# A change to a kernel

A Trainium2 kernel in raw Bass. Each change is traced through the code before it is run; then its result is given, and at the end why.

## The inputs

From the reference program:

~~~python
kernel_name = 'mk_vit_tower_d2_tok_img768_r4_accd10'
~~~

The reference program's inputs, by name, type and shape:

~~~text
x: float32 [4, 3, 224, 224]
L0_tok_conv_w: float32 [192, 3, 4, 4]
L0_tok_conv_b: float32 [192]
L0_tok_k_w: float32 [96, 192]
L0_tok_k_b: float32 [96]
L0_tok_v_w: float32 [96, 192]
L0_tok_v_b: float32 [96]
L0_tok_q_w: float32 [96, 192]
L0_tok_q_b: float32 [96]
L0_tok_proj_w: float32 [192, 96]
L0_tok_proj_b: float32 [192]
L0_attn_Wq: float32 [192, 64]
L0_attn_Wk: float32 [192, 64]
L0_attn_Wv: float32 [192, 192]
L0_attn_Wf: float32 [192, 64]
L0_attn_bf: float32 [64]
L0_attn_Wo: float32 [192, 192]
L0_attn_gamma: float32 [192]
L0_attn_beta: float32 [192]
L0_ffn_w1: float32 [192, 96]
L0_ffn_b1: float32 [96]
L0_ffn_w2: float32 [96, 8]
L0_ffn_b2: float32 [8]
L0_ffn_down_w: float32 [8, 192, 256]
L0_ffn_down_b: float32 [8, 256]
L0_ffn_up_w: float32 [8, 256, 192]
L0_ffn_gamma: float32 [192]
L0_ffn_beta: float32 [192]
L1_attn_w_qkv: float32 [576, 192]
L1_attn_w_proj: float32 [192, 192]
L1_attn_b_proj: float32 [192]
L1_ffn_w_in: float32 [1024, 192]
L1_ffn_g_in: float32 [192]
L1_ffn_w_out: float32 [192, 512]
L1_ffn_g_out: float32 [512]
~~~

## The kernel

This version passes the check below. Parts that the changes do not touch are left out, as marked.

~~~python
from contextlib import ExitStack
import concourse.bass as bass
from concourse import mybir
F32 = mybir.dt.float32
F32R = mybir.dt.float32r
BF16 = mybir.dt.bfloat16
U32 = mybir.dt.uint32
I32 = mybir.dt.int32
ACT = mybir.ActivationFunctionType
ALU = mybir.AluOpType
AX = mybir.AxisListType
B = 4
TOK = 3136
D = 192
KC = 96
T = 112
TPI = TOK // T
NT = B * TPI
CH = 448
TPC = CH // T
CPI = TOK // CH
NC = B * CPI
X1 = 49
# ... lines 24 to 33 stand in the diff
REGION = TOK * B + CH
NTILE = 2 * TOK * B // CH + E - 1
ROWS = E * REGION + (E - 1) * CH
def allocator(nc, ctx, held=None):
    def sb(name, shape, dt=F32):
        return ctx.enter_context(nc.sbuf_tensor(name, shape, dt))
    def ps(name, shape, dt=F32):
        return ctx.enter_context(nc.psum_tensor(name, shape, dt))
    def sem(name):
        s = ctx.enter_context(nc.semaphore(name))
        if held is not None:
            held.append(s)
        return s
    return sb, ps, sem
def mixer_phase(nc, ins, h, bns, eye, held):
    with ExitStack() as ctx:
        sb, ps, sem = allocator(nc, ctx, held)
        conv = sb("conv", [KC, 2, X1])
        wqkv = sb("wqkv", [KC, 3, 2, 96])
        bqkv = sb("bqkv", [1, 3, 96])
        projT = sb("projT", [96, D + 1])
# ... lines 55 to 72 stand in the diff
        rden = sb("rden", [T, TPC, 1])
        pscore = [ps(f"pscore{i}", [128, 2, 512]) for i in range(2)]
        ppre = [ps(f"ppre{i}", [T, 512]) for i in range(2)]
# ... lines 76 to 82 stand in the diff
        folded = sem("folded")
        y_mm = sem("y_mm")
        y_out = sem("y_out")
        pre_mm = sem("pre_mm")
        pre_max = sem("pre_max")
        max_ready = sem("max_ready")
        shift_mm = sem("shift_mm")
        y_shifted = sem("y_shifted")
        scores = sem("scores")
        exped = sem("exped")
        pv = sem("pv")
        o_out = sem("o_out")
        proj_mm = sem("proj_mm")
        proj_out = sem("proj_out")
# ... lines 97 to 102 stand in the diff
            sp.dma_start(conv[:], ins["conv"]).then_inc(w_in, 16)
            sp.dma_start(wqkv[:], ins["wqkv"]).then_inc(w_in, 16)
            sp.dma_start(bqkv[:], ins["bqkv"]).then_inc(w_in, 16)
            sp.dma_start(projT[:], ins["projT"]).then_inc(w_in, 16)
            sp.dma_start(projb[:], ins["projb"]).then_inc(w_in, 16)
# ... lines 108 to 138 stand in the diff
                for j in range(SLOTS):
                    act.wait_ge(scores, g * SLOTS + j + 1)
                    if j >= 3:
                        act.wait_ge(pv, g * SLOTS + j - 2)
                    elif j == 0 and not (isinstance(g, int) and g == 0):
                        act.wait_ge(pv, g * SLOTS)
                    if j < SLOTS - 1:
                        nc.scalar.activation(prob[j % 3][:, :, :], pscore[j % 2][:, :, 0:CH],
                                             ACT.Exp).then_inc(exped, 1)
# ... lines 148 to 155 stand in the diff
                slots(g)
        @block.tensor
        def _(pe):
            pe.wait_ge(w_in, 16 * 7)
            for i in range(3):
                for c in range(2):
                    pe.matmul(pmisc[0:96, i * 64:i * 64 + X1], wqkv[:, i, c, :], conv[:, c, :],
                              start=(c == 0), stop=False)
                pe.matmul(pmisc[0:96, i * 64:i * 64 + X1], bqkv[:, i, :], e48[:, 0:X1],
                          start=False, stop=True).then_inc(fold_mm, 1)
            pe.wait_ge(folded, 5)
            pe.matmul(ppre[0][0:X1, 0:XS], wT[:, 0, 0:X1], wT[:, 1, 0:XS], start=True, stop=True).then_inc(fold_mm, 1)
            pe.matmul(pout[:, 0:D + 1], wT[:, 2, :], projT[:], start=True, stop=False)
# ... lines 169 to 211 stand in the diff
                    pe.wait_ge(o_out, g)
                if j < SLOTS - 1:
                    for i in range(2):
                        mm = pe.matmul(pout[i * LO:(i + 1) * LO, 0:CH], xkey[b % 2][:, 2 * j + i, :],
                                       prob[j % 3][:, i, :], start=(j == 0), stop=(i == 1 and j == SLOTS - 2),
                                       tile_position=(0, i * LO))
                else:
                    mm = pe.matmul(pout[0:LO, 0:CH], xkey[b % 2][:, 2 * j, :], prob[j % 3][:, 0, :],
                                   start=False, stop=True, tile_position=(0, 0))
                mm.then_inc(pv, 1)
            def project(g, r):
                for i in range(2):
                    q = 2 * r + i
# ... lines 225 to 273 stand in the diff
            project(NC - 1, 1)
        @block.vector
# ... lines 276 to 282 stand in the diff
            nc.vector.tensor_copy(wT[:, 1:3, 0:X1],
                                  pmisc[0:96, 64:192].rearrange("p (i c) -> p i c", i=2)[:, :, 0:X1]).then_inc(folded, 1)
            nc.vector.tensor_copy(wT[:, 1, LO:XS], pmisc[0:96, 64:64 + X1]).then_inc(folded, 1)
            nc.vector.tensor_copy(wT[:, 2, LO:XS], pmisc[0:96, 128:128 + X1]).then_inc(folded, 1)
            dve.wait_ge(fold_mm, 5)
            nc.vector.tensor_copy(A2[0:X1, :], ppre[0][0:X1, 0:XS]).then_inc(folded, 1)
# ... lines 289 to 312 stand in the diff
                    dve.wait_ge(scores, g * SLOTS)
# ... lines 314 to 322 stand in the diff
                nc.vector.reciprocal(rden[:, 2 * r:2 * r + 2, :], two[:, :, D:D + 1]).then_inc(proj_rden, 1)
                dve.wait_ge(proj_rden, 2 * g + r + 1)
                for i in range(2):
                    nc.vector.tensor_scalar(h[:, g * TPC + 2 * r + i, :], two[:, i, 0:D], rden[:, 2 * r + i, :], None,
                                            ALU.mult).then_inc(proj_out, 1)
# ... lines 328 to 343 stand in the diff
                    take_projected(g - 1, 0)
# ... lines 345 to 358 stand in the diff
            dve.wait_ge(proj_out, 4 * NC)
            take_stats(NC - 1)
def inverse_root(nc, dve, link, out, var, root, t):
    link(nc.vector.reciprocal(root, root))
    link(nc.vector.tensor_tensor(t, root, root, ALU.mult))
    link(nc.vector.tensor_tensor(t, t, var, ALU.mult))
    link(nc.vector.tensor_scalar(t, t, -0.5, 1.5, ALU.mult, ALU.add))
    return nc.vector.tensor_tensor(out, root, t, ALU.mult)
def finish_stats(nc, name, bns, mean, rstd, vtok, eps, held=(), own=None):
    with ExitStack() as ctx:
        sb, ps, sem = allocator(nc, ctx, own)
# ... lines 370 to 372 left out
        done = sem(f"stats_{name}")
        ready = sem(f"var_{name}_ready")
        rooted = sem(f"root_{name}_ready")
        block = ctx.enter_context(nc.Block())
        if held:
            @block.sync
# ... lines 379 to 381 left out
        @block.scalar
# ... lines 383 to 386 left out
        @block.vector
        def _(dve):
            nc.vector.tensor_tensor(mean[:], bns[:, :, 1], bns[:, :, 4], ALU.add).then_inc(done, 1)
            nc.vector.tensor_tensor(dif[:], bns[:, :, 1], bns[:, :, 4], ALU.subtract).then_inc(done, 1)
            nc.vector.tensor_tensor(var[:], bns[:, :, 2], bns[:, :, 5], ALU.add).then_inc(done, 1)
            dve.wait_ge(done, 3)
            nc.vector.tensor_scalar(mean[:], mean[:], 0.5, None, ALU.mult).then_inc(done, 1)
            nc.vector.scalar_tensor_tensor(dif[:], dif[:], D / 4, dif[:], ALU.mult, ALU.mult).then_inc(done, 1)
            dve.wait_ge(done, 5)
            nc.vector.tensor_tensor(var[:], var[:], dif[:], ALU.add).then_inc(done, 1)
            dve.wait_ge(done, 6)
            nc.vector.tensor_scalar(vtok[:], var[:], 1.0 / D, None, ALU.mult).then_inc(done, 1)
            dve.wait_ge(done, 7)
            nc.vector.tensor_scalar(var[:], vtok[:], eps, None, ALU.add).then_inc(ready, 1)
            count = [7]
            def link(ins):
                count[0] = count[0] + 1
                ins.then_inc(done, 1)
                dve.wait_ge(done, count[0])
# ... lines 406 to 408 left out
def retention_phase(nc, ins, h, bns, mean, rstd, eye, held):
    M = 64
    V1 = D + 1
    with ExitStack() as ctx:
        sb, ps, sem = allocator(nc, ctx, held)
# ... lines 414 to 429 left out
        xT = sb("xT2", [KC, 2, CH])
# ... lines 431 to 458 left out
        S = {n: sem(f"{n}_2") for n in names}
        block = ctx.enter_context(nc.Block())
# ... lines 461 to 473 left out
            def chunk(g, first=False):
                if not first:
                    pool.wait_ge(S["rst_out"], g)
                pool.wait_ge(S["agg_out"], g + 1)
                nc.gpsimd.tensor_tensor(veps[:], agg[:, :, 1], eps5[:], ALU.add).then_inc(S["poolc"], 1)
                pool.wait_ge(S["poolc"], g + 1)
                nc.gpsimd.tensor_tensor(rst[:], veps[:], mhalf[:], ALU.pow).then_inc(S["rst_out"], 1)
# ... lines 481 to 484 left out
        def _(pe):
# ... lines 486 to 501 left out
            def project(g):
                pe.wait_ge(S["xT_out"], g + 1)
                for dst, w, done in ((pff, wff, "ff_mm"), (pqk, wqk, "qk_mm")):
                    for c in range(2):
                        mm = pe.matmul(dst[:, 0:CH], w[:, c, :], xT[:, c, :], start=(c == 0), stop=(c == 1))
                    mm.then_inc(S[done], 1)
# ... lines 508 to 525 left out
            def attend(g, reset, first):
# ... lines 527 to 531 left out
                for q in range(TPC):
# ... lines 533 to 535 left out
                    pe.matmul(pst[:, 0:V1], ktok[:, q, :], vt[:, q, :], start=(reset and q == 0), stop=True,
                              skip_group_check=True).then_inc(S["st_mm"], 1)
                    mm = pe.matmul(num, at[:, q, :], vt[:, q, :], start=True, stop=(reset and q == 0),
                                   skip_group_check=True)
                    if not (reset and q == 0):
                        mm = pe.matmul(num, qt[:, q * T:(q + 1) * T], snap[:, q, :], start=False, stop=True,
                                       skip_group_check=True)
# ... lines 543 to 559 left out
            def chunk(g, reset=False, first=False, last=False):
                weights(g)
                if not last:
                    transpose_x(g + 1)
                attend(g, reset, first)
                if not last:
                    project(g + 1)
                transpose_n(g)
                if not last:
                    values(g + 1)
                wo_out(g, last)
# ... lines 571 to 585 left out
        def _(act):
            nc.scalar.preload_act_table_set("natural_log_exp_and_others")
            act.wait_ge(S["w_ready"], 10)
            def take_n(g):
                act.wait_ge(S["ntr_mm"], g + 1)
                nc.scalar.copy(nT[:, :, :], ptr[:, :, 0:CH]).then_inc(S["nT_out"], 1)
# ... lines 592 to 607 left out
            def chunk(g, last=False):
                act.wait_ge(S["ktr_mm"], g + 1)
                nc.scalar.copy(ktok[:, :, 0:M],
                               pff[0:T, 0:TPC * 128].rearrange("p (q m) -> p q m", q=TPC)[:, :, 0:M]).then_inc(
                    S["ktok_out"], 1)
                for q in range(TPC):
                    act.wait_ge(S["st_mm"], g * TPC + q + 1)
                    nc.scalar.copy(snap[:, (q + 1) % TPC, :], pst[:, 0:V1]).then_inc(S["snap_out"], 1)
                if not last:
                    gate_and_values(g + 1)
                else:
                    take_n(g)
# ... lines 620 to 624 left out
        def _(dve):
# ... lines 626 to 646 left out
            def take_x(g):
                dve.wait_ge(S["xtr_mm"], g + 1)
                nc.vector.tensor_copy(xT[:, :, :], ptr[:, :, 0:CH]).then_inc(S["xT_out"], 1)
# ... lines 650 to 680 left out
            def scan(g, reset, sums=None):
                dve.wait_ge(S["gate_out"], 2 * g + 2)
                nc.vector.tensor_tensor_scan(cum[:], ones[:], gate[:], 0.0 if reset else tail[:],
                                             ALU.mult, ALU.subtract).then_inc(S["dvec"], 1)
# ... lines 685 to 713 left out
            def chunk(g, reset_next=False, first=False, last=False, enter=True):
                if not first:
                    dve.wait_ge(S["h_out"], g)
                dve.wait_ge(S["at_mm"], g + 1)
                nc.vector.tensor_tensor(at[:, :, :], pat[:, 0:CH].rearrange("p (q t) -> p q t", q=TPC),
                                        mask[:, :].unsqueeze(1).broadcast_to([T, TPC, T]), ALU.mult).then_inc(S["at_out"], 1)
                if not last:
                    take_x(g + 1)
                if not first:
                    add_bias(g - 1)
                if enter:
                    normalise(g + 2)
                if not first:
                    dve.wait_ge(S["bias_out"], g)
                    nc.vector.tensor_copy(spare[:], eye[0:T, 0:1])
                    take_stats(g - 1)
                sums_out(g)
                if not last:
                    gate_in(g + 1)
                    elu_in(g + 1)
                sums_stats(g)
                if last:
                    sums_aggr(g)
                else:
                    scan(g + 1, reset_next, g)
                    q_and_k(g + 1)
                add_out(g)
# ... lines 741 to 765 left out
        sb, ps, sem = allocator(nc, ctx)
# ... lines 767 to 783 left out
def route_phase(nc, ins, h, mean, rstd, eye, weights, gate, slot, shift, tile_e, tile_r, rows_in):
    down, uph, upl = weights
    G3 = 3
    with ExitStack() as ctx:
        sb, ps, sem = allocator(nc, ctx)
# ... lines 789 to 793 left out
        before = sb("before3", [T, T])
# ... lines 795 to 813 left out
        run = sb("run3", [T, E])
# ... lines 815 to 819 left out
        more = sb("more3", [T, E, TOK * B // CH])
# ... lines 821 to 835 left out
        S = {n: sem(f"{n}_3") for n in names}
        stage_in = [sem(f"stage{i}_in_3") for i in range(2)]
        scattered = [sem(f"scattered{i}_3") for i in range(G3)]
        block = ctx.enter_context(nc.Block())
# ... lines 840 to 886 left out
            def chunk(g, i, n, first=False, last=False, enter=True):
                if not first:
                    pool.wait_ge(S["begun"], g)
                pool.wait_ge(S["idx_out"], g + 1)
                nc.gpsimd.tensor_tensor(spare[:], ones[:, 0:1], ones[:, 0:1], ALU.mult).then_inc(S["begun"], 1)
                for q in range(TPC):
                    for k in range(2):
                        nc.gpsimd.indirect_dma_start(
                            rows_in, bass.IndirectOffsetOnAxis(ap=idx[i][:, 2 * q + k:2 * q + k + 1], axis=0),
                            xn[i][:, q, :], None).then_inc(scattered[i], 16)
# ... lines 897 to 900 left out
        def _(pe):
# ... lines 902 to 923 left out
            def logits(g):
                pe.wait_ge(S["r1_out"], g + 1)
                for q in range(TPC):
                    mm = pe.matmul(plg[:, q * E:(q + 1) * E], r1[:, q * T:(q + 1) * T], w2[:], start=True, stop=True,
                                   skip_group_check=True)
                mm.then_inc(S["lg_mm"], 1)
            def rank(g):
# ... lines 931 to 933 left out
                pe.matmul(out[:, 1:TPC + 1, :], ones[:], sel[:, 0:1, :].broadcast_to([T, TPC, E]), start=True, stop=False,
                          skip_group_check=True)
                pe.matmul(out[:, 1:TPC, :], before[:], sel[:, 1:TPC, :], start=False, stop=False, skip_group_check=True)
                for q in range(1, TPC):
                    mm = pe.matmul(out[:, q + 1:TPC + 1, :], ones[:],
                                   sel[:, q:q + 1, :].broadcast_to([T, TPC - q, E]), start=False, stop=(q == TPC - 1),
                                   skip_group_check=True)
                mm.then_inc(S["rank_mm"], 1)
            def chunk(g, i, n, first=False, last=False, enter=True):
                if not last:
                    front(g + 1)
                    transposes(xn[(i + 1) % 3])
                rank(g)
                if not last:
                    router(g + 1)
                    logits(g + 1)
# ... lines 950 to 972 left out
            def chunk(g, i, n, first=False, last=False, enter=True):
                if not last:
                    take_x(g + 1)
                    take_r1(g + 1)
                    take_ex(g + 1)
                if first:
                    high(1)
                    high(2)
                if last:
                    high(3)
                    high(4)
# ... lines 984 to 990 left out
        def _(dve):
# ... lines 992 to 1052 left out
            def split_low(n):
# ... lines 1054 to 1059 left out
                else:
                    rows = slice(0, 64 if n == 2 else 128)
                    nc.vector.tensor_tensor(lo[rows], src[rows], hi[rows].bitcast(F32),
                                            ALU.subtract).then_inc(S["split"], 1)
            def chunk(g, i, n, first=False, last=False, enter=True):
                link, count = linker(g)
                choose(g, link)
                if not last:
                    take_low(g + 1)
                gates(g, link)
                places(g, i, link)
                if not last:
                    softmax_head(g + 1)
                if enter:
                    normalise(g + 2, (i + 2) % 3, n + (1 if i else 0))
                if first:
                    split_low(1)
                    split_low(2)
# ... lines 1078 to 1114 left out
def tile_phase(nc, ins, eye, weights, slot, place, shift, tile_e, tile_r, rows_in, rows_out):
    down, uph, upl = weights
    with ExitStack() as ctx:
        sb, ps, sem = allocator(nc, ctx)
# ... lines 1119 to 1131 left out
        py = [ps(f"py3_{i}", [T, 2, 512]) for i in range(2)]
        names = ("w_in", "xtr_mm", "xT_out", "xL_out", "down_mm", "z_out", "zl_out", "up_mm", "y_out", "dvec")
        S = {n: sem(f"{n}_3b") for n in names}
        x_in = [sem(f"x_in{i}_3b") for i in range(2)]
        y_store = [sem(f"y_store{i}_3b") for i in range(2)]
        wd_in = [sem(f"wd_in{i}_3b") for i in range(2)]
        block = ctx.enter_context(nc.Block())
# ... lines 1139 to 1146 left out
        def after(t, n):
            return not isinstance(t, int) or t >= n
        @block.sync
        def _(sp):
            sp.dma_start(downb[:], ins["downb"]).then_inc(S["w_in"], 16)
            def rows(ap, t):
# ... lines 1153 to 1178 left out
        def _(pe):
# ... lines 1180 to 1201 left out
            def up(t, i):
# ... lines 1203 to 1206 left out
                for q in range(TPC):
                    cols = slice(q * T, (q + 1) * T)
                    for m in range(2):
                        for n, (zz, w) in enumerate(((zh, uph), (zl, uph), (zh, upl))):
                            mm = pe.matmul(py[i][:, q // 2, (q % 2) * D:(q % 2 + 1) * D], zz[i][m][:, cols],
                                           w[:, bass.ds(2 * e + m, 1), :], start=(m + n == 0), stop=(m + n == 3),
                                           skip_group_check=True)
# ... lines 1214 to 1269 left out
        def _(dve):
# ... lines 1271 to 1275 left out
            def take_y(t, i, n):
                if not isinstance(t, int) or t >= 2:
                    dve.wait_ge(y_store[i], 16 * n)
                for pair in range(2):
                    dve.wait_ge(S["up_mm"], 2 * t + pair + 1)
                    nc.vector.tensor_copy(yb[i][:, 2 * pair:2 * pair + 2, :].rearrange("p q d -> p (q d)"),
                                          py[i][:, pair, 0:2 * D]).then_inc(S["y_out"], 1)
# ... lines 1283 to 1306 left out
def linear_attention_phase(nc, ins, h, bns, mean, rstd, eye, gate, place, rows_out):
# ... lines 1308 to 1310 left out
    with ExitStack() as ctx:
        sb, ps, sem = allocator(nc, ctx)
# ... lines 1313 to 1339 left out
        xh = sb("xh4", [128, 2, CH], F32R)
        xl = sb("xl4", [128, CH], F32R)
# ... lines 1342 to 1361 left out
        S = {n: sem(f"{n}_4") for n in names}
        gathered = [sem(f"gathered{i}_4") for i in range(2)]
        block = ctx.enter_context(nc.Block())
# ... lines 1365 to 1415 left out
        def _(pe):
# ... lines 1417 to 1450 left out
            def map_out(b, c):
                for r in range(2):
                    n = b * PAIRS + 2 * c + r
                    pe.wait_ge(S["h_out"], n + 1)
                    for i in range(2):
# ... lines 1456 to 1458 left out
                        mm = pe.matmul(dst, xTB[:, ts], wimg[0:RB + 1, 1, :], start=False, stop=True,
                                       skip_group_check=True)
# ... lines 1461 to 1667 left out
                    nc.vector.tensor_copy(wh[:, :, dst], wT[:, :, src]).then_inc(S["split"], 1)
# ... lines 1669 to 1706 left out
def bit_ffn_phase(nc, ins, h, bns, mean, rstd, var, eye, out):
    HID = 512
    MAGIC = 12582912.0
    with ExitStack() as ctx:
        sb, ps, sem = allocator(nc, ctx)
# ... lines 1712 to 1728 left out
        xq = sb("xq5", [T, TPC, D], BF16)
        xT = sb("xT5", [KC, 2, CH], BF16)
# ... lines 1731 to 1755 left out
        S = {n: sem(f"{n}_5") for n in names}
        block = ctx.enter_context(nc.Block())
# ... lines 1758 to 1760 left out
        def _(sp):
# ... lines 1762 to 1764 left out
            def store(g):
                sp.wait_ge(S["o_out"], 2 * g + 2)
                sp.dma_start(out_t[:, bass.ds(g * TPC, TPC), :], ho[:]).then_inc(S["stored"], 16)
# ... lines 1768 to 1771 left out
        def _(pool):
# ... lines 1773 to 1777 left out
            def weigh(g, pair):
                for q in (2 * pair, 2 * pair + 1):
                    if g:
                        pool.wait_ge(S["yr_out"], g)
                    pool.wait_ge(S["y_out"], g * TPC + q + 1)
# ... lines 1783 to 1791 left out
        def _(pe):
# ... lines 1793 to 1806 left out
            def into(g, q):
                if g * TPC + q >= 2:
                    pe.wait_ge(S["y_out"], g * TPC + q - 1)
# ... lines 1810 to 1822 left out
            def enter(g):
# ... lines 1824 to 1826 left out
            def outof(g, pair):
                if 2 * g + pair:
                    pe.wait_ge(S["o_out"], 2 * g + pair)
# ... lines 1830 to 1854 left out
        def _(act):
# ... lines 1856 to 1859 left out
            def take_x(g):
                act.wait_ge(S["xtr_mm"], g + 1)
                nc.scalar.copy(xT[:, :, :], pxt[:, :, :]).then_inc(S["xT_out"], 1)
# ... lines 1863 to 1866 left out
            def squares(g, q):
# ... lines 1868 to 1871 left out
                act.wait_ge(S["y_out"], g * TPC + q + 1)
# ... lines 1873 to 1878 left out
            def take_y(g):
                for half in range(2):
                    act.wait_ge(S["ytr_mm"], 2 * g + half + 1)
                    nc.scalar.copy(yT[:, 2 * half:2 * half + 2, :],
                                   pyt[:, half, 0:2 * CH].rearrange("p (k c) -> p k c", k=2)).then_inc(S["yT_out"], 1)
# ... lines 1884 to 1905 left out
        def _(dve):
# ... lines 1907 to 1912 left out
            def largest_in(g):
                dve.wait_ge(S["xg_out"], g + 1)
                nc.vector.tensor_reduce(am[:], xg[:], AX.X, ALU.max, apply_absolute_value=True).then_inc(S["am_out"], 1)
# ... lines 1916 to 1934 left out
            nc.vector.tensor_reduce(wsum[:, 1:2], wout[:], AX.XY, ALU.add, apply_absolute_value=True).then_inc(S["wc"], 1)
# ... lines 1936 to 1952 left out
            def quant_in(g):
# ... lines 1954 to 1965 left out
                nc.vector.tensor_scalar(xq[:], xr[:], MAGIC, None, ALU.subtract).then_inc(S["xq_out"], 1)
            def gated(g, q):
# ... lines 1968 to 1971 left out
                nc.vector.scalar_tensor_tensor(y[:, q, :], pup[q % 2][0:T], dx[g % 2][:, q:q + 1], sg[q % 2][:],
                                               ALU.mult, ALU.mult).then_inc(S["y_out"], 1)
# ... lines 1974 to 1985 left out
            def quant_y(g):
# ... lines 1987 to 1990 left out
                if g:
                    dve.wait_ge(S["o_out"], 2 * g)
# ... lines 1993 to 2001 left out
            def result(g, pair):
# ... lines 2003 to 2010 left out
                st.then_inc(S["o_out"], 1)
# ... lines 2012 to 2037 left out
        sb, ps, sem = allocator(nc, ctx)
# ... lines 2039 to 2052 left out
def kernel(**inputs):
    import numpy as np
    import concourse.bacc as bacc
    from concourse.bass_utils import run_bass_kernel_spmd as run
    f = {k: np.ascontiguousarray(v) for k, v in inputs.items()}
    lay = {}
    x = f["x"].reshape(B, 3, 56, 4, 56, 4).transpose(0, 1, 3, 5, 2, 4).reshape(B, 48, TOK)
    x1 = np.ones((B, X1, TOK), np.float32)
# ... lines 2061 to 2067 stand in the diff
    conv[:, 48] = f["L0_tok_conv_b"]
    lay["conv"] = conv.reshape(2, KC, X1).transpose(1, 0, 2)
    w = np.stack([f["L0_tok_q_w"].T, f["L0_tok_k_w"].T, f["L0_tok_v_w"].T])
    lay["wqkv"] = w.reshape(3, 2, KC, 96).transpose(2, 0, 1, 3)
    lay["bqkv"] = np.stack([f["L0_tok_q_b"], f["L0_tok_k_b"], f["L0_tok_v_b"]])[None]
    projT = np.zeros((96, D + 1), np.float32)
    projT[:, 0:D] = f["L0_tok_proj_w"].T
    lay["projT"] = projT
    projb = np.ones((1, D + 1), np.float32)
    projb[0, 0:D] = f["L0_tok_proj_b"]
    lay["projb"] = projb
    e48 = np.zeros((1, 128), np.float32)
    e48[0, 48] = e48[0, LO + 48] = 1.0
    lay["e48"] = e48
    lay["eye"] = np.eye(128, dtype=np.float32)
    def pieces(w, n=2):
        return w.reshape(n, w.shape[0] // n, -1).transpose(1, 0, 2)
    lay["wqk"] = pieces(np.concatenate([f["L0_attn_Wq"], f["L0_attn_Wk"]], 1))
    lay["wff"] = pieces(np.concatenate([f["L0_attn_Wf"], f["L0_attn_Wf"]], 1))
    lay["bff"] = np.concatenate([f["L0_attn_bf"], f["L0_attn_bf"]])[:, None]
# ... lines 2088 to 2091 left out
    lay["sgn"] = np.repeat(np.float32([1.0, -1.0]), 64)[:, None]
    lay["mask"] = np.triu(np.ones((T, T), np.float32))
    E = 8
    def parts(w):
        return np.stack([w[0:128], np.concatenate([w[128:D], w[128:D]], 0)], 1)
    lay["w1"] = parts(f["L0_ffn_w1"])
    lay["b1"] = f["L0_ffn_b1"][:, None]
    lay["w2"] = np.concatenate([f["L0_ffn_w2"], f["L0_ffn_b2"][None]], 0)
# ... lines 2100 to 2102 left out
    lay["gam3"] = np.broadcast_to(f["L0_ffn_gamma"], (T, D))
# ... lines 2104 to 2118 left out
    arrays, ins = {}, {}
# ... lines 2120 to 2122 left out
        ins[name] = nc.dram_tensor(f"in_{name}", a.shape, mybir.dt.from_np(a.dtype), kind="ExternalInput").ap()
# ... lines 2124 to 2127 left out
~~~

## The check

Each version is built for the chip and then run in the instruction-level simulator with its race detector on. The run must end, and the outputs must be finite and agree with the reference within bounds. A version can fail by a data race, a semaphore race, a deadlock, NaN or inf, wrong values, a read of memory that it has not written, or a refusal by the build. The simulator fills memory that was never written with NaN and refuses most reads of bytes that still belong to an earlier tile.

## Change 1, to the kernel above

~~~diff
--- before.py
+++ after.py
@@ -24,10 +24,17 @@
 LO = 64
 XS = LO + X1
 KT = 25
-KEYS = KT * 128
+KEYS_A = 1600
+KEYS_B = TOK - KEYS_A
+HALF = 1664
+BLOCKS = KEYS_B // 512
+REST = KEYS_A - KEYS_B
+UNITS = 2 * BLOCKS * TPC + 1
 ZMIN = -13.815509557963773
 SHIFT_SLOT = 11
 PROJECT_SLOTS = (2, 4)
+EXTRA_SLOTS = (2, 4, 6)
+Y_SLOT = 7
 SLOTS = 13
 E = 8
 HID = 256
@@ -55,18 +62,21 @@
         projb = sb("projb", [1, D + 1])
         e48 = sb("e48", [1, 128])
         wT = sb("wT", [96, 3, 128])
-        A2 = sb("A2", [XS, XS])
+        A2 = sb("A2", [X1, XS])
         W2 = sb("W2", [128, D + 1])
         eyer = sb("eyer", [T, T], F32R)
-        x32 = [sb(f"x32_{i}", [XS, KEYS]) for i in range(2)]
-        xhl = [sb(f"xhl_{i}", [XS, KEYS], F32R) for i in range(2)]
+        xq = sb("xq", [X1, TOK])
+        x32 = sb("x32", [XS, HALF])
+        xh = [sb(f"xh_{i}", [XS, HALF], F32R) for i in range(2)]
+        xl = [sb(f"xl_{i}", [XS, HALF], F32R) for i in range(2)]
         xkey = [sb(f"xkey_{i}", [128, KT, LO]) for i in range(2)]
+        ynext = sb("ynext", [XS, CH])
         y32 = sb("y32", [XS, CH])
         ysum = sb("ysum", [XS, CH])
         yh1 = sb("yh1", [XS, CH], F32R)
         yh = sb("yh", [XS, CH], F32R)
         yl = sb("yl", [XS, CH], F32R)
-        pmax = sb("pmax", [T, TPC, CPI])
+        pmax = sb("pmax", [T, TPC, 2 * BLOCKS + 1])
         negmax = sb("negmax", [T, TPC, XS], F32R)
         prob = [sb(f"prob{i}", [128, 2, CH]) for i in range(3)]
         oT = sb("oT", [128, CH])
@@ -76,7 +86,11 @@
         pout = ps("pout", [128, 512])
         pmisc = ps("pmisc", [128, 512])
         w_in = sem("w_in")
-        x_in = [sem(f"x_in{i}") for i in range(2)]
+        x_in = sem("x_in")
+        key_in = [sem(f"key_in{i}") for i in range(2)]
+        xq_in = sem("xq_in")
+        y_hi = sem("y_hi")
+        y_kept = sem("y_kept")
         zeroed = sem("zeroed")
         x_split = sem("x_split")
         fold_mm = sem("fold_mm")
@@ -97,6 +111,8 @@
         dvec = sem("dvec")
         proj_rden = sem("proj_rden")
         stat_out = sem("stat_out")
+        units = [(q, half, block) for q in range(TPC) for block in range(BLOCKS) for half in range(2)]
+        units.insert(2 * BLOCKS, (0, 0, BLOCKS))
         block = ctx.enter_context(nc.Block())
         @block.sync
         def _(sp):
@@ -108,31 +124,44 @@
             sp.dma_start(e48[:], ins["e48"]).then_inc(w_in, 16)
             sp.dma_start(eye[:], ins["eye"]).then_inc(w_in, 16)
             for b in range(B):
-                if b < 2:
-                    sp.wait_ge(zeroed, b + 1)
+                if b == 0:
+                    sp.wait_ge(zeroed, 1)
                 else:
+                    sp.wait_ge(x_split, 2 * b)
+                sp.dma_start(x32[0:X1, 0:KEYS_A], ins["xT"][b][:, 0:KEYS_A]).then_inc(x_in, 16)
+                sp.dma_start(x32[LO:XS, 0:KEYS_B], ins["xT"][b][:, KEYS_A:TOK]).then_inc(x_in, 16)
+                if b >= 2:
                     sp.wait_ge(pv, SLOTS * CPI * (b - 1))
-                sp.dma_start(x32[b % 2][0:X1, 0:TOK], ins["xT"][b]).then_inc(x_in[b % 2], 16)
-                sp.dma_start(x32[b % 2][LO:XS, 0:TOK], ins["xT"][b]).then_inc(x_in[b % 2], 16)
-                sp.dma_start(xkey[b % 2][:], ins["xkey"][b]).then_inc(x_in[b % 2], 16)
+                sp.dma_start(xkey[b % 2][:], ins["xkey"][b]).then_inc(key_in[b % 2], 16)
+                if b >= 1:
+                    sp.wait_ge(y_mm, CPI * b)
+                sp.dma_start(xq[:], ins["xT"][b]).then_inc(xq_in, 16)
         @block.gpsimd
         def _(pool):
-            nc.gpsimd.memset(x32[0][:], 0.0).then_inc(zeroed, 1)
-            nc.gpsimd.memset(x32[1][:], 0.0).then_inc(zeroed, 1)
+            nc.gpsimd.memset(x32[:], 0.0).then_inc(zeroed, 1)
             nc.gpsimd.memset(negmax[:].bitcast(F32), 0.0).then_inc(zeroed, 1)
             nc.gpsimd.memset(wT[:], 0.0).then_inc(zeroed, 1)
+            pool.wait_ge(zeroed, 3)
+            nc.gpsimd.memset(A2[:], 0.0).then_inc(zeroed, 1)
             pool.wait_ge(zeroed, 4)
-            nc.gpsimd.memset(A2[:], 0.0).then_inc(zeroed, 1)
-            pool.wait_ge(zeroed, 5)
-            for b in range(1, B):
-                pool.wait_ge(x_in[b % 2], 48 * (b // 2 + 1))
-                pool.wait_ge(x_split, 2 * b)
+            def split(b):
+                pool.wait_ge(x_in, 32 * (b + 1))
                 if b >= 2:
                     pool.wait_ge(pv, SLOTS * CPI * (b - 1))
-                nc.gpsimd.tensor_copy(xhl[b % 2][:], x32[b % 2][:]).then_inc(x_split, 1)
+                nc.gpsimd.tensor_copy(xh[b % 2][:], x32[:]).then_inc(x_split, 1)
                 pool.wait_ge(x_split, 2 * b + 1)
-                nc.gpsimd.tensor_tensor(xhl[b % 2][LO:XS, :], x32[b % 2][LO:XS, :],
-                                        xhl[b % 2][LO:XS, :].bitcast(F32), ALU.subtract).then_inc(x_split, 1)
+                nc.gpsimd.tensor_tensor(xl[b % 2][:], x32[:], xh[b % 2][:].bitcast(F32),
+                                        ALU.subtract).then_inc(x_split, 1)
+            for g in range(NC):
+                pool.wait_ge(y_out, g + 1)
+                if g:
+                    pool.wait_ge(pre_max, g * UNITS)
+                nc.gpsimd.tensor_copy(yh1[:], ynext[:]).then_inc(y_hi, 1)
+                if g:
+                    pool.wait_ge(y_shifted, 2 * g)
+                nc.gpsimd.tensor_copy(y32[:], ynext[:]).then_inc(y_kept, 1)
+                if g % CPI == 3 and g // CPI + 1 < B:
+                    split(g // CPI + 1)
         @block.scalar
         def _(act):
             def slots(g):
@@ -148,8 +177,12 @@
                     else:
                         nc.scalar.activation(prob[j % 3][:, 0, :], pscore[j % 2][:, 0, 0:CH],
                                              ACT.Exp).then_inc(exped, 1)
-            act.wait_ge(x_in[0], 48)
-            nc.scalar.copy(xhl[0][:], x32[0][:]).then_inc(x_split, 1)
+                act.wait_ge(pv, (g + 1) * SLOTS)
+                if not (isinstance(g, int) and g == 0):
+                    act.wait_ge(proj_mm, 2 * g)
+                nc.scalar.copy(oT[:], pout[:, 0:CH]).then_inc(o_out, 1)
+            act.wait_ge(x_in, 32)
+            nc.scalar.copy(xh[0][:], x32[:]).then_inc(x_split, 1)
             nc.scalar.preload_act_table(ACT.Exp)
             slots(0)
             with act.Fori(1, NC) as g:
@@ -169,43 +202,50 @@
             pe.matmul(pout[:, 0:D + 1], e48[:], projb[:], start=False, stop=True).then_inc(fold_mm, 1)
             pe.wait_ge(folded, 8)
             def make_y(g, b, c):
-                pe.matmul(pmisc[0:XS, 0:CH], A2[:], x32[b % 2][:, bass.ds(c * CH, CH)],
+                pe.matmul(pmisc[0:XS, 0:CH], A2[:], xq[:, bass.ds(c * CH, CH)],
                           start=True, stop=True).then_inc(y_mm, 1)
-            def first_scores(g, b, k):
-                q, kc = k // CPI, k % CPI
-                pe.wait_ge(pre_max, g * TPC * CPI + k - 1) if k >= 2 else pe.wait_ge(pre_max, g * TPC * CPI)
-                pe.matmul(ppre[k % 2][:, 0:CH], yh1[:, q * T:(q + 1) * T],
-                          xhl[b % 2][:, kc * CH:(kc + 1) * CH], start=True, stop=True).then_inc(pre_mm, 1)
+            def first_scores(g, b, u):
+                q, half, block = units[u]
+                rows = slice(half * LO, half * LO + X1)
+                before = [v for v in range(u) if units[v][1] == half]
+                pe.wait_ge(pre_max, g * UNITS + (before[-1] + 1 if before else 0))
+                if block < BLOCKS:
+                    pe.matmul(ppre[half][:, :], yh1[rows, q * T:(q + 1) * T],
+                              xh[b % 2][rows, block * 512:(block + 1) * 512], start=True, stop=True,
+                              tile_position=(half * LO, 0)).then_inc(pre_mm, 1)
+                    return
+                for q in range(TPC):
+                    mm = pe.matmul(ppre[half][:, q * REST:(q + 1) * REST], yh1[rows, q * T:(q + 1) * T],
+                                   xh[b % 2][rows, BLOCKS * 512:KEYS_A], start=True, stop=True,
+                                   tile_position=(half * LO, 0), skip_group_check=True)
+                mm.then_inc(pre_mm, 1)
             def shift(g):
                 pe.wait_ge(max_ready, (g + 1) * TPC)
                 for q in range(TPC):
                     mm = pe.matmul(pmisc[0:XS, q * T:(q + 1) * T], negmax[:, q, :], eyer[:],
                                    start=True, stop=True)
                 mm.then_inc(shift_mm, 1)
-            def slot_scores(g, b, j, between=lambda: None):
+            def slot_scores(g, b, j, half, passes=(0, 0, 0), run=lambda half: half):
                 if j >= 2:
                     pe.wait_ge(exped, g * SLOTS + j - 1)
                 elif j == 0:
                     pe.wait_ge(exped, g * SLOTS)
-                if j == 0:
-                    pe.wait_ge(y_shifted, 2 * g + 1)
-                    for i in range(2):
-                        pe.matmul(pscore[0][:, i, 0:CH], xhl[b % 2][:, i * 128:(i + 1) * 128], yh[:],
-                                  start=True, stop=False)
-                    pe.wait_ge(y_shifted, 2 * g + 2)
-                    for i in range(2):
-                        mm = pe.matmul(pscore[0][:, i, 0:CH], xhl[b % 2][:, i * 128:(i + 1) * 128], yl[:],
-                                       start=False, stop=True)
-                    mm.then_inc(scores, 1)
-                    return
-                for i in range(2 if j < SLOTS - 1 else 1):
-                    k = 2 * j + i
-                    out, keys = pscore[j % 2][:, i, 0:CH], xhl[b % 2][:, k * 128:(k + 1) * 128]
-                    pe.matmul(out, keys, yh[:], start=True, stop=False)
-                    mm = pe.matmul(out, keys, yl[:], start=False, stop=True)
-                    if j == SLOTS - 1 or i == 1:
-                        mm.then_inc(scores, 1)
-                    between()
+                keys = slice(j * 128, (j + 1) * 128)
+                for n, (x, y) in enumerate(((xh, yh), (xl, yh), (xh, yl))):
+                    if n != 1 and passes[n // 2]:
+                        half = run(half)
+                    if j == 0 and n == 0:
+                        pe.wait_ge(y_shifted, 2 * g + 1)
+                    if j == 0 and n == 2:
+                        pe.wait_ge(y_shifted, 2 * g + 2)
+                    for i in (1 - half, half) if j < SLOTS - 1 else (0,):
+                        rows = slice(i * LO, i * LO + X1)
+                        mm = pe.matmul(pscore[j % 2][:, i, 0:CH], x[b % 2][rows, keys], y[rows], start=(n == 0),
+                                       stop=(n == 2), tile_position=(i * LO, 0))
+                mm.then_inc(scores, 1)
+                if passes[2]:
+                    half = run(half)
+                return half
             def slot_pv(g, b, j):
                 pe.wait_ge(exped, g * SLOTS + j + 1)
                 if j == 0:
@@ -225,49 +265,61 @@
                     mm = pe.matmul(pmisc[0:T, i * (D + 1):(i + 1) * (D + 1)], oT[:, q * T:(q + 1) * T], W2[:],
                                    start=True, stop=True, skip_group_check=True)
                 mm.then_inc(proj_mm, 1)
-            def chunk(g, b, nxt, first=False, last=False):
-                todo = list(range(TPC * CPI)) if nxt is not None else []
-                def first_pass():
-                    if todo:
-                        first_scores(g + 1, nxt[0], todo.pop(0))
-                slot_scores(g, b, 0)
+            def chunk(g, b, nxt, after, first=False):
+                todo = list(range(UNITS)) if nxt is not None else []
+                def first_pass(half):
+                    if not todo:
+                        return half
+                    u = todo.pop(0)
+                    first_scores(g + 1, nxt[0], u)
+                    return units[u][1]
+                half = slot_scores(g, b, 0, 1)
                 for j in range(SLOTS):
-                    if j == 1 and nxt is not None:
-                        pe.wait_ge(y_out, 2 * (g + 2) - 1)
-                    run = first_pass if 1 <= j < SHIFT_SLOT else lambda: None
-                    if j < SLOTS - 1:
-                        slot_scores(g, b, j + 1, run)
                     if j == 0 and nxt is not None:
-                        if not first:
-                            pe.wait_ge(y_shifted, 2 * g + 2)
+                        pe.wait_ge(y_hi, g + 2)
                         if nxt[0] != b:
                             pe.wait_ge(x_split, 2 * (nxt[0] + 1))
-                        make_y(g + 1, *nxt)
+                            pe.wait_ge(key_in[nxt[0] % 2], 16 * (nxt[0] // 2 + 1))
+                    if j < SLOTS - 1:
+                        passes = (j < SHIFT_SLOT, j < SHIFT_SLOT, j in EXTRA_SLOTS)
+                        half = slot_scores(g, b, j + 1, half, passes, first_pass)
                     if j in PROJECT_SLOTS and not first:
                         if j == PROJECT_SLOTS[0]:
                             pe.wait_ge(o_out, g)
-                            if nxt is not None:
-                                pe.wait_ge(y_out, 2 * (g + 2))
                         else:
                             pe.wait_ge(proj_out, 4 * g - 2)
                         project(g - 1, PROJECT_SLOTS.index(j))
+                    if j == Y_SLOT and after is not None:
+                        if after[0] != b and nxt[0] == b:
+                            pe.wait_ge(xq_in, 16 * (after[0] + 1))
+                        if not first:
+                            pe.wait_ge(proj_out, 4 * g)
+                        make_y(g + 2, *after)
                     if j == SHIFT_SLOT and nxt is not None:
-                        if not first:
+                        if after is not None:
+                            pe.wait_ge(y_out, g + 3)
+                        elif not first:
                             pe.wait_ge(proj_out, 4 * g)
                         shift(g + 1)
                     slot_pv(g, b, j)
-                    run()
             pe.wait_ge(x_split, 2)
+            pe.wait_ge(key_in[0], 16)
+            pe.wait_ge(xq_in, 16)
             make_y(0, 0, 0)
+            pe.wait_ge(y_out, 1)
+            pe.wait_ge(y_hi, 1)
+            make_y(1, 0, 1)
+            for u in range(UNITS):
+                first_scores(0, 0, u)
             pe.wait_ge(y_out, 2)
-            for k in range(TPC * CPI):
-                first_scores(0, 0, k)
             shift(0)
             for b in range(B):
-                chunk(b * CPI, b, (b, 1), first=(b == 0))
-                with pe.Fori(1, CPI - 1) as c:
-                    chunk(b * CPI + c, b, (b, c + 1))
-                chunk(b * CPI + CPI - 1, b, (b + 1, 0) if b + 1 < B else None)
+                chunk(b * CPI, b, (b, 1), (b, 2), first=(b == 0))
+                with pe.Fori(1, CPI - 2) as c:
+                    chunk(b * CPI + c, b, (b, c + 1), (b, c + 2))
+                more = b + 1 < B
+                chunk(b * CPI + CPI - 2, b, (b, CPI - 1), (b + 1, 0) if more else None)
+                chunk(b * CPI + CPI - 1, b, (b + 1, 0) if more else None, (b + 1, 1) if more else None)
             pe.wait_ge(o_out, NC)
             project(NC - 1, 0)
             pe.wait_ge(proj_out, 4 * NC - 2)
@@ -276,7 +328,7 @@
         def _(dve):
             dve.wait_ge(w_in, 16 * 7)
             nc.vector.tensor_copy(eyer[:], eye[0:T, 0:T]).then_inc(folded, 1)
-            dve.wait_ge(zeroed, 5)
+            dve.wait_ge(zeroed, 4)
             dve.wait_ge(fold_mm, 3)
             nc.vector.tensor_scalar(wT[:, 0, 0:X1], pmisc[0:96, 0:X1], 96 ** -0.5, None,
                                     ALU.mult).then_inc(folded, 1)
@@ -289,24 +341,31 @@
             nc.vector.tensor_copy(W2[:], pout[:, 0:D + 1]).then_inc(folded, 1)
             nc.vector.memset(pmax[:], 0.0).then_inc(folded, 1)
             dve.wait_ge(x_split, 1)
-            nc.vector.tensor_tensor(xhl[0][LO:XS, :], x32[0][LO:XS, :], xhl[0][LO:XS, :].bitcast(F32),
-                                    ALU.subtract).then_inc(x_split, 1)
+            nc.vector.tensor_tensor(xl[0][:], x32[:], xh[0][:].bitcast(F32), ALU.subtract).then_inc(x_split, 1)
             def take_y(g):
                 dve.wait_ge(y_mm, g + 1)
-                nc.vector.tensor_copy(yh1[:], pmisc[0:XS, 0:CH]).then_inc(y_out, 1)
-                nc.vector.tensor_copy(y32[:], pmisc[0:XS, 0:CH]).then_inc(y_out, 1)
-            def take_max(g, k):
-                q, kc = k // CPI, k % CPI
-                dve.wait_ge(pre_mm, g * TPC * CPI + k + 1)
-                nc.vector.reduce_max(pmax[:, q, kc:kc + 1], ppre[k % 2][:, 0:CH], AX.X).then_inc(pre_max, 1)
-                if kc == CPI - 1:
-                    dve.wait_ge(pre_max, g * TPC * CPI + k + 1)
+                if not (isinstance(g, int) and g == 0):
+                    dve.wait_ge(y_kept, g)
+                nc.vector.tensor_copy(ynext[:], pmisc[0:XS, 0:CH]).then_inc(y_out, 1)
+            def take_max(g, u):
+                q, half, block = units[u]
+                dve.wait_ge(pre_mm, g * UNITS + u + 1)
+                if block < BLOCKS:
+                    nc.vector.reduce_max(pmax[:, q, 2 * block + half:2 * block + half + 1], ppre[half][:, :],
+                                         AX.X).then_inc(pre_max, 1)
+                else:
+                    nc.vector.reduce_max(pmax[:, :, 2 * BLOCKS],
+                                         ppre[half][:, 0:TPC * REST].rearrange("p (q k) -> p q k", q=TPC),
+                                         AX.X).then_inc(pre_max, 1)
+                done = [v for v in range(u + 1) if units[v][0] == q and units[v][2] < BLOCKS]
+                if len(done) == 2 * BLOCKS and u >= 2 * BLOCKS:
+                    dve.wait_ge(pre_max, g * UNITS + u + 1)
                     nc.vector.tensor_reduce(negmax[:, q, X1 - 1:XS:LO],
-                                            pmax[:, q:q + 1, :].broadcast_to([T, 2, CPI]),
+                                            pmax[:, q:q + 1, :].broadcast_to([T, 2, 2 * BLOCKS + 1]),
                                             AX.X, ALU.max, negate=True).then_inc(max_ready, 1)
             def shift_y(g, first=False):
                 dve.wait_ge(shift_mm, g + 1)
-                dve.wait_ge(y_out, 2 * (g + 1))
+                dve.wait_ge(y_kept, g + 1)
                 nc.vector.tensor_tensor(ysum[:], y32[:], pmisc[0:XS, 0:CH], ALU.add).then_inc(dvec, 1)
                 dve.wait_ge(dvec, g + 1)
                 if not first:
@@ -314,9 +373,6 @@
                 nc.vector.tensor_copy(yh[:], ysum[:]).then_inc(y_shifted, 1)
                 dve.wait_ge(y_shifted, 2 * g + 1)
                 nc.vector.tensor_tensor(yl[:], ysum[:], yh[:].bitcast(F32), ALU.subtract).then_inc(y_shifted, 1)
-            def take_o(g):
-                dve.wait_ge(pv, (g + 1) * SLOTS)
-                nc.vector.tensor_copy(oT[:], pout[:, 0:CH]).then_inc(o_out, 1)
             def take_projected(g, r):
                 dve.wait_ge(proj_mm, 2 * g + r + 1)
                 two = pmisc[0:T, 0:2 * (D + 1)].rearrange("p (i c) -> p i c", i=2)
@@ -328,16 +384,17 @@
             def take_stats(g):
                 for q in range(TPC):
                     nc.vector.bn_stats(bns[:, g * TPC + q, :], h[:, g * TPC + q, :]).then_inc(stat_out, 1)
-            def chunk(g, first=False, last=False):
+            def chunk(g, first=False, last=False, enter=True):
                 if not last:
-                    take_y(g + 1)
-                    for k in range(TPC * CPI):
-                        if not first and k in (5, 11):
-                            take_projected(g - 1, (5, 11).index(k))
-                        if not first and k == 14:
+                    for u in range(UNITS):
+                        if not first and u in (8, 13):
+                            take_projected(g - 1, (8, 13).index(u))
+                        if not first and u == 16:
                             dve.wait_ge(proj_out, 4 * g)
-                        take_max(g + 1, k)
-                        if not first and k == 14:
+                        if enter and u == 19:
+                            take_y(g + 2)
+                        take_max(g + 1, u)
+                        if not first and u == 16:
                             take_stats(g - 1)
                     shift_y(g + 1)
                 else:
@@ -345,14 +402,15 @@
                     take_projected(g - 1, 1)
                     dve.wait_ge(proj_out, 4 * g)
                     take_stats(g - 1)
-                take_o(g)
             take_y(0)
-            for k in range(TPC * CPI):
-                take_max(0, k)
+            take_y(1)
+            for u in range(UNITS):
+                take_max(0, u)
             shift_y(0, first=True)
             chunk(0, first=True)
-            with dve.Fori(1, NC - 1) as g:
+            with dve.Fori(1, NC - 2) as g:
                 chunk(g)
+            chunk(NC - 2, enter=False)
             chunk(NC - 1, last=True)
             take_projected(NC - 1, 0)
             take_projected(NC - 1, 1)
@@ -2061,7 +2119,9 @@
     x1[:, 0:48] = x
     lay["xT"] = x1
     keys = np.zeros((B, KT * 128, LO), np.float32)
-    keys[:, 0:TOK, 0:X1] = x1.transpose(0, 2, 1)
+    tok = np.concatenate([np.arange(j * 128, j * 128 + 128) + i * KEYS_A for j in range(KT // 2) for i in range(2)]
+                         + [np.arange(KT // 2 * 128, KEYS_A)])
+    keys[:, 0:TOK, 0:X1] = x1.transpose(0, 2, 1)[:, tok]
     lay["xkey"] = keys.reshape(B, KT, 128, LO).transpose(0, 2, 1, 3)
     conv = np.zeros((D, X1), np.float32)
     conv[:, 0:48] = f["L0_tok_conv_w"].reshape(D, 48)
~~~

### Trace

1. Hunks in order.
- Constants: KEYS_A 1600, KEYS_B 1536, HALF 1664, BLOCKS 3, REST 64, UNITS 25, EXTRA_SLOTS (2,4,6), Y_SLOT 7.
- Buffers: A2 [49,113]; new xq, ynext, xh, xl; one x32; pmax [112,4,7].
- Semaphores x_in, key_in, xq_in, y_hi, y_kept; list `units`.
- SP: split key loads, xq load. Pool: three memsets plus A2, split(b), yh1 and y32 copies.
- ACT: takes over the oT copy from pout.
- PE: make_y from xq; first_scores and slot_scores on row tiles 0 and 64; new chunk schedule; prologue makes y(0) and y(1).
- DVE: take_y writes ynext; take_max by unit; take_o removed.
- Host: key order permuted.

2. Space per partition: xq 12544 B, x32+xh+xl 5×6656 = 33280 B, ynext 1792 B, against 4×12800 before. Smaller. PSUM is unchanged.

3. Loads. `x_in` gets 32 per image; b≥1 waits x_split ≥ 2b, so no two images are in flight, and x32's readers for b-1 are done. xq(b) waits y_mm ≥ 7b; make_y(7b-1) gives 7b, the last reader of image b-1. PE waits `xq_in, 16*(after[0]+1)` in chunk 7b+5, after make_y(7b+6) in chunk 7b+4 raised y_mm to 7(b+1). No cycle. xkey(b≥2) waits pv ≥ 91(b-1), the end of image b-2.

4. Prologue on pmisc. make_y(1) follows `y_out ≥ 1`; shift(0) follows `y_out ≥ 2`. take_y(1) waits y_kept ≥ 1; yh1(0) reading ynext is the earlier Pool instruction. Pool g=1 waits pre_max ≥ 25 before yh1 and y_shifted ≥ 2 before y32. ysum read y32 before both y_shifted increments. Closed.

5. pmisc in steady state, chunk g. project(g-1,0) at j=2 writes pmisc; was shift_y(g) done reading it? slot_scores(g,0) waits y_shifted ≥ 2g+2, which follows ysum through dvec. j=4 waits proj_out ≥ 4g-2; j=7 waits 4g before make_y(g+2); j=11 waits y_out ≥ g+3, take_y(g+2). With after None, proj_out ≥ 4g. Each handover has its line. In chunk 0, make_y(2) is covered by y_shifted ≥ 2.

6. Unit placement. Two units at each j=0..10, plus one at j=2,4,6: 22+3 = 25. j=0: 0,1; j=1: 2,3; j=2: 4,5,6; j=3: 7,8; j=4: 9,10,11; j=5: 12,13; j=6: 14,15,16; j=7: 17,18; j=8: 19,20; j=10: 23,24.
Halves: u0..5 alternate 0,1; u6 is (0,0,3), half 0; from u7, odd u is half 0, even half 1.
Deadlock? DVE does take_projected(g-1,0) before take_max(8); project 0 is issued at j=2 after unit 6, which needs take_max(4). Free. take_projected 1 precedes take_max(13); project 1 at j=4 follows unit 11, needing take_max(9). Free. take_y(g+2) precedes take_max(19); make_y follows unit 18, needing take_max(16). It also needs y_kept ≥ g+2: Pool step g+1, waiting y_shifted ≥ 2g+2 and pre_max ≥ 25(g+1), both from the chunk before. split(b+1) at Pool step 7b+3 waits pv ≥ 91b, already passed, and x_in, loaded after x_split ≥ 2(b+1). No cycle.

7. ppre banks. Each unit waits pre_max ≥ base + previous same-half unit + 1; units 0 and 1 wait 25g'. ppre[0] is written only from row tile 0, ppre[1] only from row tile 64; the fold matmul is ordered through `folded ≥ 8`. pscore[:, i] is a [128,512] fp32 bank per i, written from row tile i·64 only; slot 12 writes i=0 from tile 0. The Trainium skill, PSUM — Partial Sum Buffer, says different row tiles must not write one bank at once; no bank has two here. The pmisc writers make_y, project and shift all start at row 0.

8. pmax and negmax. Reductions fire at u=6 (q0), 12, 18, 24; u6 writes column 6 for all q first. Each waits pre_max ≥ base+u+1. Overwrite of pmax next chunk: take_max waits pre_mm, behind shift on PE, which waited max_ready. negmax rewrite follows shift_y's shift_mm wait. Closed.

9. Removed take_o, moved to ACT. The waits that went: DVE's `pv ≥ (g+1)·13`, now on ACT, plus `proj_mm ≥ 2g`, which orders the oT write after project(g-1,1). pout's next write waits o_out ≥ g at j=0 of slot_pv. DVE's shift_y(g+1) writes yh after `scores, g*SLOTS` (13(g+1) there), so slot 12 has read yh, yl. prob and pscore waits are unchanged in form. ACT's oT copy of g precedes exp(g+1,0); PE waits o_out ≥ g+1 after slot_scores(g+1,1), which has no exped wait at j=1. Free.

10. xh/xl reuse. split(b≥2) waits pv ≥ 91(b-1), past every score on image b-2. Readers of the new image wait x_split ≥ 2(b+1) in chunk 7b+6; increments arrive strictly in order (ACT, DVE, then Pool pairs with a wait between). For split(1), the first Pool increment follows x_in ≥ 64, itself behind x_split ≥ 2. yh1(g+1) is read after y_hi ≥ g+2; the prologue waits y_hi ≥ 1. y_out into ynext(g+1) waits y_kept, the second Pool reader; both copies are elementwise on the same partitions, so each Q7 core runs them in order, and both only read ynext. Whether the detector takes y_kept as covering the yh1 read, the Trainium skill does not say; PE's y_hi ≥ g+2 wait precedes make_y(g+2), and the prologue's `y_hi ≥ 1` precedes make_y(1), so y_mm carries that order explicitly.

11. First reads. x32 is memset whole, so xh, xl are written whole; columns 1600..1663 are zero. ynext covers all 113 rows since A2 has 113 columns. A2 [0:49] is written by DVE; does another line (289 region) still write A2[LO:XS]? The diff context shows the W2 copy directly after, and `folded` totals eyer, wT×4, A2, W2, pmax = 8, matching the wait. wT[:,1,LO:XS] duplicates the k fold, so y rows 64..112 equal rows 0..48.

12. Values. Old: [xh;xl]·[y;y] halves. New per half: xh·yh + xl·yh + xh·yl, dropping only xl·yl. Negmax goes into rows 48 and 112, against the ones row of each half. Slot j, i: keys j·128 + i·1600, xkey tile 2j+i; `tok` matches, 3072 + 64 = 3136. Slot 12: keys 1536..1599 real, 64 zero columns give exp(0) = 1 against zero xkey rows. The maxima cover 1536+64+1536 keys. Last trips: chunk 26 has after None and enter False; chunk 27 has nxt None; Pool step 27 waits pre_max ≥ 675 of 700 and y_shifted ≥ 54 of 56.

13. Legality. K=49 at start partitions 0 and 64 with matching tile_position, outputs at partition 0, width ≤ 512. Pool touches SBUF only, inputs share start partition 0. Float32r matmuls on row tile 64 are new; the Trainium skill does not say whether they are limited.

14. Weighing. No fault was found on the printed lines. The riskiest new access is make_y and shift sharing pmisc with take_y, closed by `pe.wait_ge(y_out, g + 3)` and `proj_out, 4 * g`. Residual risks are a build refusal on the tiled float32r matmuls and an order the detector sees as missing. The forecast is a pass.

Verdict before the run: it passes the check (chance of passing: 70 in 100).

### Result

The version failed with a data race.

~~~text
PsumBankConflict: PSUM bank conflict (core 0): PE WRITE(pmisc) and the earlier DVE READ(pmisc) both use PSUM bank 7, partitions 0-31, and nothing orders them: the earlier instruction is DVE instruction #1199 and engine PE is only synchronized with DVE instructions through #1196.
Prior Instruction I-4437 : DVE TensorScalarPtr out=[dt.float32@h_set+20544:[[21504, 112], [1, 192]]] in=[dt.float32@pmisc_set+193:[[512, 112], [1, 192]], dt.float32@rden_set+3:[[4, 112], [1, 1]]] op0=AluOpType.mult reverse0=False op1=AluOpType.bypass reverse1=False apply_transpose=False is_tensor_scalar_addr=False is_scalar_tensor_tensor=False is_tensor_tensor_scan=False negate_second_output=False  update:S[proj_out]++1
Current Instruction I-3966 :  PE Matmult wait:S[o_out]>=28 out=[dt.float32@pmisc_set:[[512, 112], [1, 193]]] in=[dt.float32@W2_set:[[193, 128], [1, 193]], dt.float32@oT_set:[[448, 128], [1, 112]]] start_tensor_calc=True stop_tensor_calc=True tile_size=(128, 128) tile_position=(0, 0) 
~~~

## Trying a fix

The message sets PE's project(NC - 1, 0), the matmul with `S[o_out]>=28`, against DVE #1199's read of pmisc. Its output offset 20544 is 107·192, tile 107 = 26·4 + 3, so it is the last multiply of take_projected(26, 1), bringing proj_out to 108. PE is ordered only through #1196, three instructions earlier: chunk 27 waits proj_out ≥ 106 at j = 4, and with nxt and after None both `proj_out, 4 * g` waits are skipped. Before the change DVE ran take_o after take_projected, so o_out carried that read. Moving the oT copy to ACT removed this order: ACT waits only pv and proj_mm. PE must wait proj_out ≥ 4·27. The epilogue is the place, since earlier chunks reach their next pmisc write through printed waits.

~~~diff
--- before.py
+++ after.py
@@ -322,4 +322,5 @@
                 chunk(b * CPI + CPI - 1, b, (b + 1, 0) if more else None, (b + 1, 1) if more else None)
             pe.wait_ge(o_out, NC)
+            pe.wait_ge(proj_out, 4 * NC - 4)
             project(NC - 1, 0)
             pe.wait_ge(proj_out, 4 * NC - 2)
~~~

The wait for 108 counts both multiplies of take_projected(26, 1), so DVE #1199 precedes the write. DVE issues them without needing project(27, 0), so no deadlock forms, and increments 109 onward follow that project, so the count is safe. No space changes. Every other o_out wait was recounted and keeps its order on pmisc and pout. The remaining risk is another missing order that this message hid, for example over ynext; a pass is likely. Chance of passing: 88 in 100.

The patched version passed the check.

The run confirms that one wait, for 108, cures the fault; the patched version was not run on a chip. It orders only the write that lacked an order: the next wait, `4 * NC - 2`, already needs 110. ACT keeps the oT copy, so no part of the change is given up. The first matmul of `project(NC - 1, 0)` can no longer overlap those reads. With it the check reports no other missing order.

## Why change 1 failed

The rule comes from the Trainium skill, PSUM — Partial Sum Buffer: two engines on one bank × quadrant need an order, even on disjoint columns, as here (0..192 against 193..384). The second matmul of `project` also overwrites the columns being read. Before the change `take_o(g)` ran on DVE behind `take_projected(g - 1, 1)`, so its o_out increment protected these lines.

On a chip an overlap would give a collision error and wrong data, but only timing decides it, and eight slots of PE work lie between; not run.

The trace in hindsight. No step visited the epilogue `pe.wait_ge(o_out, NC)`, `project(NC - 1, 0)`. Step 5 says "With after None, proj_out ≥ 4g. Each handover has its line." That holds for chunk 26 only: the wait sits under `j == SHIFT_SLOT and nxt is not None`, which chunk 27 skips. Step 12 noted "chunk 27 has nxt None" without carrying it back to pmisc.

Step 9 says "The waits that went: DVE's `pv ≥ (g+1)·13`". It did not ask what else o_out had carried when DVE raised it. The diff prints the removed call `take_o(g)` just below `dve.wait_ge(proj_out, 4 * g)` and `take_stats(g - 1)`. Step 14's "No fault was found" rests on these two steps.

Step 10 also miscounts, without bearing on the fault: in chunk 7b+6 `nxt[0]` is b+1, so the wait is x_split ≥ 2(b+2), not 2(b+1).

To carry over. When an instruction that increments a semaphore moves to another engine, list the instructions and the waits that stood before it on the old engine and recheck every waiter of that semaphore. Run the last trip and the epilogue with real values, since guarded waits drop out there.
